# Starting the first item's products on half of the gathered rows: split first two blocks of batch 0 on the vector engine

A Trainium2 kernel in raw Bass, reviewed for correctness before it was run.

## The reference

~~~python
import numpy as np
import jax
import jax.numpy as jnp
def _softmax(x, axis=-1):
    return jax.nn.softmax(x, axis=axis)
def _gelu(x):
    return jax.nn.gelu(x, approximate=True)
def _silu(x):
    return jax.nn.silu(x)
def _sigmoid(x):
    return jax.nn.sigmoid(x)
def _layernorm(x, axis=-1, eps=1e-05):
    m = jnp.mean(x, axis=axis, keepdims=True)
    v = jnp.var(x, axis=axis, keepdims=True)
    return (x - m) / jnp.sqrt(v + eps)
def _scatter_add(tgt, idx, src, axis=0):
    return tgt.at[idx].add(src)
def _segment_sum(src, seg, n):
    return jax.ops.segment_sum(src, seg, n)
kernel_name = 'mk_gnn_preln_d2_gnn_r8_4fd009'
def setup_inputs(seed: int=0):
    np.random.seed(seed)
    _w = jnp.asarray
    def _rec_inputs():
        import jax
        import jax.numpy as jnp
        _gk = jax.random.key(seed)
        x = -0.0002117 + 1 * jax.random.normal(jax.random.fold_in(_gk, 1), (1250, 512), jnp.float32)
        _s = jax.random.randint(jax.random.fold_in(_gk, 2), (20000,), 0, 1250, jnp.int32)
        _d = jax.random.randint(jax.random.fold_in(_gk, 3), (20000,), 0, 1250, jnp.int32)
        _loop = jnp.arange(1250, dtype=jnp.int32)
        src = jnp.concatenate([_s, _d, _loop])
        dst = jnp.concatenate([_d, _s, _loop])
        _o = jnp.argsort(dst, stable=True)
        src = src[_o]
        dst = dst[_o]
        edge_attr_512 = -8.16379e-05 + 0.999858 * jax.random.normal(jax.random.fold_in(_gk, 12), (41250, 512), jnp.float32)
        return (x, src, dst, edge_attr_512)
    x, src, dst, edge_attr_512 = _rec_inputs()
    def _L0_gnn_setup():
        import jax, jax.numpy as jnp
        import numpy as np
        N_NODES = 6250
        N_EDGES = 50000
        IN_DIM = 512
        OUT_DIM = 512
        key = jax.random.key(seed)
        k1, k2, k3, k4 = jax.random.split(key, 4)
        x = jax.random.normal(k1, (N_NODES, IN_DIM), dtype=jnp.float32)
        edge_index = jax.random.randint(k2, (2, N_EDGES), 0, N_NODES, dtype=jnp.int64)
        W = jax.random.normal(k3, (OUT_DIM, IN_DIM), dtype=jnp.float32) / np.sqrt(IN_DIM)
        b = jax.random.normal(k4, (OUT_DIM,), dtype=jnp.float32) * 0.01
        return {'x': x, 'edge_index': edge_index, 'W': W, 'b': b}
    _L0_gnn_all = _L0_gnn_setup()
    _L0_gnn_in = {k: v for k, v in _L0_gnn_all.items() if k in ('W', 'b')}
    del _L0_gnn_all
    def _L1_gnn_setup():
        import jax, jax.numpy as jnp
        import numpy as np
        N_NODES = 2500
        N_EDGES = 25000
        N_SEG = 16
        EXTENT = 32
        N_PATHS = 64
        OP_SIZE = N_SEG * EXTENT
        key = jax.random.key(seed)
        k1, k2, k3, k4, k5, k6 = jax.random.split(key, 6)
        x_nodes = jax.random.normal(k1, (N_NODES, OP_SIZE), dtype=jnp.float32)
        x_edges = jax.random.normal(k2, (N_EDGES, OP_SIZE), dtype=jnp.float32)
        path_coeffs = jax.random.normal(k3, (N_PATHS,), dtype=jnp.float32)
        src = jax.random.randint(k4, (N_EDGES,), 0, N_NODES, dtype=jnp.int64)
        dst = jax.random.randint(k5, (N_EDGES,), 0, N_NODES, dtype=jnp.int64)
        path_indices = jax.random.randint(k6, (N_PATHS, 3), 0, N_SEG, dtype=jnp.int64)
        return {'x_nodes': x_nodes, 'x_edges': x_edges, 'path_coeffs': path_coeffs, 'src': src, 'dst': dst, 'path_indices': path_indices}
    _L1_gnn_all = _L1_gnn_setup()
    _L1_gnn_in = {k: v for k, v in _L1_gnn_all.items() if k in ('path_coeffs', 'path_indices')}
    del _L1_gnn_all
    return {'x': x, 'src': src, 'dst': dst, 'edge_attr_512': edge_attr_512, 'L0_gnn_W': _L0_gnn_in['W'], 'L0_gnn_b': _L0_gnn_in['b'], 'L1_gnn_path_coeffs': _L1_gnn_in['path_coeffs'], 'L1_gnn_path_indices': _L1_gnn_in['path_indices']}
def reference(x, src, dst, edge_attr_512, L0_gnn_W, L0_gnn_b, L1_gnn_path_coeffs, L1_gnn_path_indices):
    import jax
    import jax.numpy as jnp
    def _L0_gnn_ref(x, edge_index, W, b):
        import jax, jax.numpy as jnp
        import numpy as np
        N_NODES = 6250
        N_EDGES = 50000
        IN_DIM = 512
        OUT_DIM = 512
        n = x.shape[0]
        loops = jnp.arange(n, dtype=edge_index.dtype)
        row = jnp.concatenate([edge_index[0], loops])
        col = jnp.concatenate([edge_index[1], loops])
        deg = jax.ops.segment_sum(jnp.ones(row.shape[0], dtype=x.dtype), row, num_segments=n)
        dis = jax.lax.rsqrt(deg)
        norm = dis[row] * dis[col]
        h = x @ W.T + b
        out = jax.ops.segment_sum(norm[:, None] * h[row], col, num_segments=n)
        return jax.nn.relu(out)
    def _L1_gnn_ref(x_nodes, x_edges, path_coeffs, src, dst, path_indices):
        import jax, jax.numpy as jnp
        import numpy as np
        N_NODES = 2500
        N_EDGES = 25000
        N_SEG = 16
        EXTENT = 32
        N_PATHS = 64
        OP_SIZE = N_SEG * EXTENT
        n_nodes = x_nodes.shape[0]
        x1 = x_nodes[src].reshape(-1, N_SEG, EXTENT)
        x2 = x_edges.reshape(-1, N_SEG, EXTENT)
        i1, i2, i3 = (path_indices[:, 0], path_indices[:, 1], path_indices[:, 2])
        contrib = path_coeffs[None, :, None] * x1[:, i1, :] * x2[:, i2, :]
        edge_out = jnp.zeros((x2.shape[0], N_SEG, EXTENT), x_nodes.dtype).at[:, i3, :].add(contrib)
        out = jnp.zeros((n_nodes, OP_SIZE), x_nodes.dtype).at[dst].add(edge_out.reshape(-1, OP_SIZE))
        return out
    edge_index = jnp.stack([src, dst])
    h = jnp.maximum(_layernorm(x, axis=-1), 0.0)
    x = x + _L0_gnn_ref(h, edge_index, L0_gnn_W, L0_gnn_b)
    h = jnp.maximum(_layernorm(x, axis=-1), 0.0)
    x = x + _L1_gnn_ref(h, edge_attr_512, L1_gnn_path_coeffs, src, dst, L1_gnn_path_indices)
    return x
_drawn_inputs = setup_inputs
def setup_inputs(seed=0):
    import zlib
    import numpy as np
    out = dict(_drawn_inputs(seed))
    spreads = {}
    factors = {'L0_gnn_b': 7.841}
    for name, (base, spread) in spreads.items():
        noise = np.random.default_rng([zlib.crc32(name.encode()), seed]).standard_normal(out[name].shape)
        drawn = base * np.exp(spread * noise) if base else spread * noise
        out[name] = jnp.asarray(drawn.astype(out[name].dtype))
    for name, factor in factors.items():
        out[name] = (out[name] * factor).astype(out[name].dtype)
    return out
~~~

## The kernel before

This version passed the check below.

Parts that the change does not touch are left out, as marked.

~~~python
import concourse.bass as bass
from concourse import mybir
from contextlib import ExitStack
from itertools import count
def gnn_layers_kernel(nc, x, src, dst, edge_attr, W, bias, coeffs, paths, out):
    fp32, bf16, fp16 = mybir.dt.float32, mybir.dt.bfloat16, mybir.dt.float16
    i32, u32 = mybir.dt.int32, mybir.dt.uint32
    ALU, ACT, AX = mybir.AluOpType, mybir.ActivationFunctionType, mybir.AxisListType
    ds = bass.ds
    P = 128
    N, D = x.shape
    E = edge_attr.shape[0]
    NP = coeffs.shape[0]
    U = 32
    EPS = 1e-5
    C = -(-N // P)
    assert C % 2 == 0
    LAST = N - (C - 1) * P
    K = D // P
    S4 = 4
    M = P // S4
    NORMAL, LAST_ITEM = [7, 7, 7, 6], [7, 7, 6, 6]
    CUT = [[(0, 4), (0, 4), (0, 3), (0, 3)], [(4, 7), (4, 7), (3, 7), (3, 6)]]
    CUT_LAST = [[(0, 4), (0, 4), (0, 3), (0, 3)], [(4, 7), (4, 7), (3, 6), (3, 6)]]
    T = max(NORMAL)
    TI = sum(NORMAL)
    TB = sum(b - a for a, b in CUT[0])
    FULL = E // (P * TI)
    ITEMS = FULL + 1
    SIDES = S4 * ITEMS
    SF = S4 * FULL
    LAST_EDGE = FULL * P * TI
    TAIL = (E - LAST_EDGE) % P
    TR = LAST_ITEM[-1] - 1
    AT_LAST = FULL * TI
    AT_REST = AT_LAST + sum(LAST_ITEM[:-1])
    COLS = AT_REST + TR + 1
    assert (E - LAST_EDGE) // P + 1 == sum(LAST_ITEM) and TAIL > 0
    WINDOWS = N // M + 2
    PLACES = N // P + 2
    TOP = N + 2 * M - P
    FAR, STARTS, SPREADS, TURNS = SIDES, SIDES + ITEMS, SIDES + 2 * ITEMS, SIDES + 3 * ITEMS
    KEPT = SIDES + 4 * ITEMS
    PG = 11
    G = -(-NP // PG)
    BLOCKS = [(b * PG, min((b + 1) * PG, NP)) for b in range(G)]
    RING_Q = 3
    assert 2 * G % RING_Q == 0
    LATE = 14
    SURE = NP - LATE
    assert (G - 2) * PG < SURE < (G - 1) * PG
    TURN = 2 * G
    MIX_AT, MIX_END = {1: [G - 2], 2: [G - 1], G + 1: [0], G + 2: [1], 2 * G - 2: [2, 3]}, [G - 2, G - 1]
    MIX_LAST = {1: [G - 2], 2: [G - 1], G + 1: [0], G + 2: [1], G + 3: [2], 2 * G - 2: [3]}
    HOLD = [s for s in range(2 * G - 1) if s % G < G - 1 and s not in MIX_AT]
    HOLD_LAST = [s for s in HOLD if s < G]
    RING = 2 * T
    ROWS_A = 5
    LATER = 4
    DEG_A = 6
    CW = C * P
    AW = CW + M
    KW = C * M
    AWAY = 4096
    EXACT = 256
    EARLY = 3
    PARTS = 3
    AHEAD = 4
    NOWHERE = 8192
    BANK = 512
    SEGS = D // U
    EXTRA = 4
    WIDE = D + EXTRA * U
    PAIR = 512
    assert 2 * SEGS * SEGS <= PAIR and SEGS + EXTRA <= 2 * SEGS
    FIELDS = [3, 3, 2]
    WORDS = [-(-NP // 3), -(-NP // 3), LATE // 2]
    PACKS = [0, WORDS[0], WORDS[0] + WORDS[1], sum(WORDS), sum(WORDS) + WORDS[0]]
    PAUSES = [PG // 4, 3 * PG // 4]
# ... lines 80 to 84 left out
    SIDE_AT, LAST_AT = offsets(NORMAL), offsets(LAST_ITEM)
# ... lines 86 to 109 left out
    h2_dram = nc.dram_tensor("h2_rows", (N, WIDE), fp32).ap()
    def tiles_before(cut):
        return offsets([b - a for a, b in cut])
    ctx = ExitStack()
    with ctx:
        def sb(name, shape, dt):
            return ctx.enter_context(nc.sbuf_tensor(name, shape, dt))
        def sem(name):
            return ctx.enter_context(nc.semaphore(name))
# ... lines 119 to 216 left out
        S = sb("S", [P, NP * U], fp32)
# ... lines 218 to 242 left out
        psum = ctx.enter_context(nc.psum_tensor("psum", [P, 8 * BANK], fp32))
        ps = [psum[:, i * BANK:(i + 1) * BANK] for i in range(8)]
        key_sums = [psum[:, s * BANK:s * BANK + KW] for s in range(2)]
        MIX = G
        assert BANK // U >= PG and MIX < 8
        BANKS = 8 * BANK
# ... lines 249 to 280 left out
        def wait_rows(eng, landed, turn, n):
            for sem_of, tiles in zip(landed, (n // 2, n - n // 2)):
                eng.wait_ge(sem_of, turn * (16 * tiles) + 16 * tiles)
        def agg_bank(c):
            return c if c < AHEAD else 4 + c % 4
        def group(turn, s):
            return turn * TURN + TURN + s + 1
        def group_before(turn, s):
# ... lines 289 to 335 left out
        def _(sp):
# ... lines 337 to 347 left out
            def load(item, turn):
                for j in range(2):
                    at = tiles_before(CUT[j])
                    sp.wait_ge(multiplied, group_before(turn, j * G + G - 1))
                    if j:
                        wait_rows(sp, x1_in[0], turn, TB)
                    for s in range(S4):
                        if j == 0 and s == EARLY:
# ... lines 356 to 358 left out
                        sp.dma_start(to, edge_full[s][:, ds(item, 1), a * D:b * D].rearrange("p b n -> p (b n)")
                                     ).then_inc(x2_in[j], 16)
            def load_last(again, turn):
                for j in range(2):
                    at = tiles_before(CUT_LAST[j])
                    sp.wait_ge(multiplied, group_before(turn, j * G + G - 1))
                    if j:
                        wait_rows(sp, x1_last[0], again, tiles_before(CUT_LAST[0])[-1])
                    for s in range(S4):
                        a, b = CUT_LAST[j][s]
# ... lines 369 to 391 left out
        def _(pool):
# ... lines 393 to 411 left out
            def key_turn(item, window, turn, sizes):
# ... lines 413 to 426 left out
                for s in range(S4):
                    pool.wait_ge(hots_ready, turn * TI + (at[s + 1] if n == TI else TI))
                    pool.sem_inc(pool_steps, 1)
                    side = slice(at[s], at[s + 1])
                    nc.gpsimd.tensor_tensor(keys[:, side], keys_next[:, side], clamped[:, side], ALU.add).then_inc(keys_ready, 1)
                pool.wait_ge(keys_ready, turn * S4 + S4)
                pool.sem_inc(pool_steps, 1)
            with pool.Fori(0, ITEMS - 1) as item:
                item_turns(pool, item, turn_count, lambda w, turn, at: key_turn(item, w, turn, NORMAL))
# ... lines 436 to 444 left out
            def add_rows(turn):
                row = pool.snap(row_before, min_val=0, max_val=TOP)
                pool.wait_ge(out_added, turn * 16 + 16)
                pool.wait_ge(acc_ready, turn + 1)
                pool.sem_inc(pool_steps, 1)
                pool.dma_start(out[ds(row, P), :], acc[:, :], accum_op=ALU.add).then_inc(out_added, 16)
            def gather(j, tiles, landed):
                for t in tiles:
                    now = src_now[:, j * TB + t:j * TB + t + 1].bitcast(u32)
                    pool.indirect_dma_start(x1[:, j * TB + t, :], None, h2_dram[:, :],
                                            bass.IndirectOffsetOnAxis(ap=now, axis=0)).then_inc(landed, 16)
            def gather_turn(item, n_place, start, turn, cuts, landed):
                col = item * TI
                for j in range(2):
                    n = tiles_before(cuts[j])[-1]
                    pool.wait_ge(multiplied, group_before(turn, j * G))
                    pool.sem_inc(pool_steps, 1)
                    nc.gpsimd.tensor_copy(src_now[:, j * TB:j * TB + n], src_cols[:, ds(col, n)]).then_inc(idx_copied, 1)
                    col = col + n
                    pool.wait_ge(idx_copied, turn * 2 + j + 1)
                    pool.wait_ge(multiplied, group_before(turn, j * G + G - 1))
                    if j == 0:
                        pool.wait_ge(agg_summed, C)
                        pool.wait_ge(xs_stored, 16 * C)
                        for i in range(2):
                            pool.wait_ge(h2_stored[i], 16 * (C // 2))
                    pool.sem_inc(pool_steps, 1)
                    gather(j, range(0, n // 2), landed[j][0])
                    gather(j, range(n // 2, n), landed[j][1])
# ... lines 474 to 476 left out
            def gather_item(item, cuts, landed):
                start = pool.value_load(meta[0:1, ds(item + STARTS, 1)], min_val=0, max_val=TOP)
                placed_turns(pool, item, turn_count, lambda w, n, turn: gather_turn(item, n, start, turn, cuts, landed))
            with pool.Fori(0, ITEMS - 1) as item:
                gather_item(item, CUT, x1_in)
            gather_item(ITEMS - 1, CUT_LAST, x1_last)
            total = pool.snap(**all_placed(turn_count))
            pool.wait_ge(out_added, total * 16 + 16)
        @block.vector
        def _(dve):
# ... lines 487 to 491 left out
            def reduce_sides(to, columns, op):
                for s in range(S4):
                    nc.vector.tensor_reduce(by_item(to)[:, :, s], side_columns(columns, s), AX.X, op)
                    last = nc.vector.tensor_reduce(to[:, SF + s:SF + s + 1], last_columns(columns, s), AX.X, op)
                return last
            nc.vector.memset(dst_i, NOWHERE).then_inc(pads_set, 1)
            nc.vector.memset(src_i, 0).then_inc(pads_set, 1)
            nc.vector.memset(xs[96:P, C - 1, :], 0.0).then_inc(pads_set, 1)
            dve.wait_ge(iota_done, 1)
            nc.vector.tensor_copy(iota_h, iota_i[:, 0:KW]).then_inc(consts_ready, 1)
            nc.vector.tensor_scalar(shift_w[:, :], iota_i[:, 0:WINDOWS], float(M), None, ALU.mult).then_inc(consts_ready, 1)
            nc.vector.tensor_copy(iota_f[:, :], iota_i[:, 0:M]).then_inc(consts_ready, 1)
            nc.vector.tensor_copy(iota_p[:, :], iota_i[:, 0:P]).then_inc(items_ready, 1)
            dve.wait_ge(iota_done, 2)
            link(nc.vector.tensor_copy(lane[:, :], lane_i[:, :]))
            def merge_paths():
# ... lines 508 to 510 left out
                def answer(n):
                    dve.wait_ge(paths_summed, n)
                    dve.sem_inc(vector_steps, 1)
                dve.wait_ge(paths_in, 48)
                nc.vector.memset(ones, 1.0)
# ... lines 516 to 558 left out
                def lay(k, val):
                    return nc.vector.tensor_scalar(by_place[:, k * NP:(k + 1) * NP], across, spread, val, ALU.is_equal, ALU.mult)
                for k, val in enumerate((first_seg, i2, i3)):
                    lay(k, val)
# ... lines 563 to 585 left out
            last_item = [ap[:, AT_LAST:COLS].rearrange("p (i c) -> p i c", i=1) for ap in (src_cols, src_i)]
            for (to, cols), cuts, sizes in ((full_items, CUT, NORMAL), (last_item, CUT_LAST, LAST_ITEM)):
                first, n = offsets(sizes), 0
                for cut in cuts:
# ... lines 590 to 599 left out
            link(nc.vector.tensor_reduce(tmp_c[:, SIDES:SIDES + ITEMS],
                                         tmp_c[:, 0:SIDES].rearrange("p (i s) -> p i s", s=S4), AX.X, ALU.max))
            nc.vector.tensor_copy(meta[:, 0:SIDES], base_f[:, :])
            nc.vector.tensor_copy(meta[:, SIDES:SIDES + ITEMS], tmp_c[:, SIDES:SIDES + ITEMS]).then_inc(meta_ready, 1)
            dve.wait_ge(paths_summed, 5)
            nc.vector.tensor_copy(laid, ps[3][:, 0:5 * NP + 4 * EXTRA])
# ... lines 606 to 618 left out
            dve.wait_ge(countsT_init, C)
            dve.sem_inc(hots_ready, TI)
            turn_count = counter(dve, "dve_turn0")
            rows = [counter(dve, f"dve_row{s}") for s in range(S4)]
            def add_counts(s, half, used):
                row = dve.snap(rows[s], min_val=0, max_val=N)
                dve.wait_ge(hots_used, used)
                dve.wait_ge(counts_added, half + 1)
                to = countsT[:, :, ds(row, M)]
                nc.vector.tensor_tensor(to, key_sums[s % 2].rearrange("p (c n) -> p c n", n=M), to,
                                        ALU.add).then_inc(counts_added, 1)
            def key_hot_turn(item, window, turn, at, sizes):
                first = offsets(sizes)
                for s in range(S4):
                    dve.wait_ge(keys_ready, turn * S4 + (s + 1))
                    for t in range(sizes[s]):
                        n = first[s] + t
                        dve.wait_ge(hots_used, turn * TI + (n + 1 + TI - RING if n >= RING else min(n + 1 + RING, TI)))
                        if t >= ROWS_A:
                            nc.vector.tensor_scalar(row_hot[s % 2][:, t, :], iota_h[:, 0:P], src_row[:, ds(item * TI + n, 1)],
                                                    None, ALU.is_equal)
                        nc.vector.tensor_scalar(key_hot[:, n % RING, :], iota_h, keys[:, n:n + 1], None,
                                                ALU.is_equal).then_inc(hots_ready, 1 if n + 1 < first[-1] else TI - n)
                        if t == min(LATER, sizes[s] - 1):
                            add_counts((s - 1) % S4, turn * S4 + s, turn * TI + (TI + first[s]))
# ... lines 644 to 653 left out
            dve.wait_ge(degrees_ready, DEG_A)
            dve.sem_inc(multiplied, TURN)
            nc.vector.tensor_scalar(dis, deg, 1.0, None, ALU.mult).then_inc(var_ready, 1)
            nc.vector.tensor_reduce(deg_max, deg, AX.X, ALU.max).then_inc(deg_max_ready, 1)
# ... lines 658 to 661 left out
            def pack_paths():
                fields = [laid[0:1, k * NP:(k + 1) * NP] for k in range(4)]
                def words(k):
                    return packed[0:1, PACKS[k]:PACKS[k + 1]].rearrange("p (w f) -> p w f", f=1)
                def part(f, n=3):
                    return to_pack[0:1, 0:n * (len_of(n))].rearrange("p (w f) -> p w f", f=n)[:, :, f:f + 1]
                def len_of(n):
                    return WORDS[0] if n == 3 else WORDS[2]
                link(nc.vector.memset(to_pack[:, :], 0.0))
                link(nc.vector.scalar_tensor_tensor(to_pack[:, 0:NP], fields[1], float(2 * SEGS), fields[0], ALU.mult, ALU.add))
# ... lines 672 to 677 left out
                link(nc.vector.tensor_scalar(late, fields[3][:, SURE:NP], float(U), None, ALU.mult))
                for first, end in BLOCKS[1:]:
                    link(nc.vector.tensor_scalar(past, fields[3][:, SURE:NP], float(first), float(BANK - PG * U), ALU.is_ge, ALU.mult))
                    link(nc.vector.tensor_tensor(late, late, past, ALU.add))
                nc.vector.scalar_tensor_tensor(words(2), part(1, 2), float(BANKS), part(0, 2), ALU.mult, ALU.add)
# ... lines 683 to 686 left out
            def place_items():
# ... lines 688 to 695 left out
                for q in range(S4):
                    rows = slice(q * M, (q + 1) * M)
                    nc.vector.tensor_tensor(row_of[rows, :], by_side[rows, :, q], first[rows, :], ALU.subtract)
                link(nc.vector.tensor_copy(meta[:, STARTS:STARTS + ITEMS], first))
                for q in range(S4):
                    rows = slice(q * M, (q + 1) * M)
                    nc.vector.tensor_scalar(row_of[rows, :], row_of[rows, :], lane[rows, :], float(-q * M), ALU.add, ALU.add)
                link(nc.vector.tensor_copy(span_i, last))
                nc.vector.tensor_scalar(span_i, span_i, 7, None, ALU.arith_shift_right)
                link(nc.vector.tensor_scalar(far_i, meta[:, FAR:FAR + ITEMS], 5, None, ALU.arith_shift_right))
                nc.vector.tensor_scalar(last, span_i, 1.0, None, ALU.add)
                link(nc.vector.tensor_scalar(places_f, far_i, 1.0, None, ALU.add))
                nc.vector.tensor_copy(meta[:, SPREADS:SPREADS + ITEMS], last)
                nc.vector.tensor_tensor(meta[:, TURNS:TURNS + ITEMS], places_f, last, ALU.mult).then_inc(items_ready, 1)
            for c in range(C + 2):
                if c == C:
# ... lines 712 to 730 left out
            dve.load(extra, packed[0:1, PACKS[4]:PACKS[4] + 2 * EXTRA])
            extra_segs = [[dve.snap(extra[k * EXTRA + n], min_val=0, max_val=SEGS - 1) for n in range(EXTRA)] for k in range(2)]
            def combine_segments(c):
                s = c % 2
# ... lines 735 to 738 left out
                link(last)
                for n in range(EXTRA):
                    last = nc.vector.scalar_tensor_tensor(h2_segs[:, s, SEGS + n:SEGS + n + 1, :], h2_segs[:, s, ds(extra_segs[1][n], 1), :],
                                                          extra_coefs[1][:, n:n + 1], scaled_segs[:, n:n + 1, :], ALU.mult, ALU.add)
                last.then_inc(extra_ready, 1)
            for c in range(C):
                dve.wait_ge(y_ready, c + 1)
                nc.vector.tensor_tensor(xs[:, c, :], xs[:, c, :], y[:, c % 2, :], ALU.add).then_inc(xs_ready, 1)
                dve.wait_ge(xs_ready, 5 * c + 1)
                nc.vector.bn_stats(stats2, xs[:, c, :]).then_inc(xs_ready, 1)
                dve.wait_ge(xs_ready, 5 * c + 2)
                nc.vector.bn_aggr(mv2, stats2).then_inc(xs_ready, 1)
                dve.wait_ge(xs_ready, 5 * c + 3)
                if c >= 2:
                    dve.wait_ge(h2_ready, c - 1)
                nc.vector.tensor_scalar(rs2[:, c % 2, 0:1], mv2[:, 1:2], EPS, None, ALU.add).then_inc(var_ready, 1)
                if c >= 1:
                    combine_segments(c - 1)
                dve.wait_ge(root_ready, c + 3)
                nc.vector.reciprocal(rs2[:, c % 2, 0:1], rs2[:, c % 2, 0:1]).then_inc(xs_ready, 1)
                dve.wait_ge(xs_ready, 5 * c + 4)
                nc.vector.tensor_scalar(rs2[:, c % 2, 1:2], mv2[:, 0:1], rs2[:, c % 2, 0:1], -1.0, ALU.mult,
                                        ALU.mult).then_inc(xs_ready, 1)
            combine_segments(C - 1)
            turn_count = counter(dve, "dve_turn1")
            words = [dve.alloc_register(f"pairs_{n}") for n in range(WORDS[0])]
            dve.wait_ge(items_ready, 2)
            kept_n = dve.value_load(n_kept, min_val=SURE, max_val=NP)
            dve.load(words, packed[0:1, PACKS[0]:PACKS[1]])
            for first in range(0, WORDS[0], len(extra)):
                thirds = extra[0:min(len(extra), WORDS[0] - first)]
                dve.load(thirds, packed[0:1, PACKS[3] + first:PACKS[3] + first + len(thirds)])
                for n, third in enumerate(thirds):
                    dve.reg_alu(third, third, PAIR * PAIR, ALU.mult)
                    dve.reg_alu(words[first + n], words[first + n], third, ALU.add)
            def segment(p, which):
                r = dve.alloc_register(f"segment{next(unpacked)}")
                word, field = words[p // FIELDS[0]], p % FIELDS[0]
                below = PAIR ** field * (2 * SEGS if which else 1)
                if below > 1:
                    dve.reg_alu(r, word, below, ALU.python_divide)
                    word = r
                if which == 0 or field < FIELDS[0] - 1:
                    dve.reg_alu(r, word, SEGS if which else 2 * SEGS, ALU.python_mod)
                return dve.snap(r, donate=True, min_val=0, max_val=SEGS - 1 + (0 if which else EXTRA))
            def product(s, first, tiles, p):
                a, b = segment(p, 0), segment(p, 1)
                return nc.vector.tensor_tensor(q[s % RING_Q][:, 0:tiles, p % PG:p % PG + 1, :], x1_segs[:, first:first + tiles, ds(a, 1), :],
                                               x2_segs[:, first:first + tiles, ds(b, 1), :], ALU.mult)
            def late_products(s, first, tiles, p, end):
                if p < end:
                    with dve.If(kept_n > p):
                        late_products(s, first, tiles, p + 2, end)
                        for m in range(p, min(p + 2, end)):
                            product(s, first, tiles, m)
            def product_slot(turn, s, block, first, tiles):
                if block == G - 2:
                    with dve.If(kept_n > BLOCKS[-1][0]):
                        dve.wait_ge(summed, group(turn, s + 1 - RING_Q))
                        dve.sem_inc(vector_steps, 1)
                        late_products(s + 1, first, tiles, *BLOCKS[-1])
                dve.wait_ge(summed, group(turn, s - RING_Q))
                dve.sem_inc(vector_steps, 1)
                if block == G - 2:
                    late_products(s, first, tiles, SURE, BLOCKS[block][1])
                for p in range(BLOCKS[block][0], min(BLOCKS[block][1], SURE)):
                    last = product(s, first, tiles, p)
                    if p % PG in PAUSES:
                        cell = (2 * s + PAUSES.index(p % PG)) * (M // 2)
                        nc.vector.memset(pause[:, cell:cell + M // 2], 0.0)
                last.then_inc(multiplied, 2 if block == G - 2 else 1)
            def product_turn(again, turn, next_item):
                for j in range(2):
                    n = tiles_before(CUT[j])[-1]
                    wait_rows(dve, x1_in[j], turn, n)
                    dve.wait_ge(x2_in[j], turn * (16 * S4) + 16 * S4)
                    for g in range(G - 1):
                        product_slot(turn, j * G + g, g, j * TB, n)
                        if j and g == 0:
                            many_next = item_turn_count(next_item)
                return many_next
            def product_last(again, turn):
                for j in range(2):
                    n = tiles_before(CUT_LAST[j])[-1]
                    wait_rows(dve, x1_last[j], again, n)
                    dve.wait_ge(x2_last[j], again * (16 * (S4 + j)) + 16 * (S4 + j))
                    for g in range(G - 1):
                        product_slot(turn, j * G + g, g, j * TB, n)
            def item_turn_count(item):
                return dve.value_load(meta[0:1, TURNS + item:TURNS + item + 1], min_val=1, max_val=WINDOWS * PLACES)
            many = item_turn_count(0)
            for item in range(ITEMS):
                with dve.Fori(0, many) as again:
                    turn = dve.snap(turn_count, min_val=0, max_val=ITEMS * WINDOWS * PLACES - 1)
                    if item < ITEMS - 1:
                        many_next = product_turn(again, turn, item + 1)
                    else:
                        product_last(again, turn)
                    dve.reg_add(turn_count, turn_count, 1)
                many = many_next
            total = dve.snap(**all_placed(turn_count))
            dve.wait_ge(rows_back, 16)
            dve.wait_ge(mixed, total + 1)
            dve.sem_inc(vector_steps, 1)
            nc.vector.tensor_tensor(acc[:, :], ps[MIX], acc[:, :], ALU.add).then_inc(rows_complete, 1)
        @block.scalar
        def _(act):
            act.wait_ge(pads_set, 3)
            for to, edges in zip(by_column(src_i), by_partition(src)):
                act.dma_start(to, edges).then_inc(idx_in, 16)
            act.dma_start(bias_b, bias.rearrange("(a n) -> a n", a=1).broadcast_to([P, D])).then_inc(small_in, 16)
            act.wait_ge(zeros_set, 2)
            for c in range(C):
                nc.scalar.activation(countsT[:, c, :], acc[:, 0:1].broadcast_to([P, AW]), ACT.Copy).then_inc(countsT_cleared, 1)
            act.wait_ge(ident_done, 1)
            act.wait_ge(countsT_cleared, C)
            for c in range(C):
                nc.scalar.activation(countsT[:, c, c * P:(c + 1) * P], ident, ACT.Copy).then_inc(countsT_init, 1)
            for k in range(K):
                act.wait_ge(w_transposed, k + 1)
                nc.scalar.activation(wT[:, k, :], ps[4 + k % 2], ACT.Copy).then_inc(wT_ready, 1)
            act.wait_ge(var_ready, 1)
            nc.scalar.activation(rstd, rstd, ACT.Sqrt).then_inc(root_ready, 1)
            act.wait_ge(norm_ready, 1)
            act.wait_ge(meta_ready, 1)
            act.wait_ge(consts_ready, 4)
            act.wait_ge(zeros_set, 2)
            turn_count = counter(act, "act_turn0")
            def save_features(c):
                act.wait_ge(hw_summed, c + 1)
                to = hw[:, c, :] if isinstance(c, int) else hw[:, ds(c, 1), :].rearrange("p c d -> p (c d)")
                nc.scalar.activation(to, ps[7], ACT.Copy).then_inc(hw_saved, 1)
            def normalise(c):
                act.wait_ge(h1_transposed, c + 1)
                nc.scalar.activation(h1, xs[:, ds(c, 1), :].rearrange("p c d -> p (c d)"), ACT.Relu,
                                     bias=shift[:, ds(c, 1)], scale=rstd[:, ds(c, 1)]).then_inc(h1_ready, 1)
            def save_transposed(c):
                act.wait_ge(h1_transposed, c + 2)
                act.wait_ge(hw_summed, c + 1)
                nc.scalar.activation(h1T, ps[6], ACT.Copy).then_inc(h1T_ready, 1)
            def row_hot_turn(item, window, turn, sizes):
                first = offsets(sizes)
                for s in range(S4):
                    act.wait_ge(hots_used, turn * TI + (SIDE_AT[S4 - 1] if s == 0 else TI + first[s - 1]))
                    n = min(ROWS_A, sizes[s])
                    for t in range(n):
# ... lines 885 to 914 left out
            def store_rows(c):
                rows = P if c < C - 1 else LAST
                act.wait_ge(extra_ready, c + 1)
                act.dma_start(h2_dram[c * P:c * P + rows, :], h2[0:rows, c % 2, :]).then_inc(h2_stored[c % 2], 16)
            for c in range(C):
                rows = P if c < C - 1 else LAST
                act.wait_ge(agg_summed, c + 1)
                nc.scalar.activation(y[:, c % 2, :], ps[agg_bank(c)], ACT.Relu, scale=dis[:, c:c + 1]).then_inc(y_ready, 1)
# ... lines 923 to 935 left out
            act.load(slots, packed[0:1, PACKS[2]:PACKS[3]])
            act.sem_inc(a_chain1, 4)
            act.wait_ge(items_ready, 2)
            turn_count = counter(act, "act_turn1")
            def place_sums(item, window, n, turn):
                v, late, shift_by, away = (place_tmp[:, i:i + 1] for i in range(4))
                def chain(step):
                    act.wait_ge(p_chain, turn * 6 + step)
                    act.sem_inc(scalar_steps, 1)
                nc.scalar.activation(v, row_of[:, ds(item, 1)], ACT.Identity, bias=shift_w[:, ds(window, 1)])
                nc.scalar.activation(shift_by, shift_w[:, ds(n * (P // M), 1)], ACT.Relu, bias=over[:, ds(item, 1)]).then_inc(p_chain, 1)
# ... lines 947 to 965 left out
            def destinations(cut, j, sizes, turn):
                at, first = tiles_before(cut), offsets(sizes)
                hots = hot[:, j * TB:j * TB + at[-1], :]
                for s in range(len(cut)):
                    for t in range(*cut[s]):
# ... lines 971 to 975 left out
            def save(block):
                for p in range(*BLOCKS[block]):
                    if p < SURE:
                        sums = ps[block][:, (p % PG) * U:(p % PG + 1) * U]
                    else:
                        n = p - SURE
                        sums = psum[:, ds(unpack(act, slots[n // 2], n % 2, 2, BANKS), U)]
                    last = nc.scalar.activation(S[:, p * U:(p + 1) * U], sums, ACT.Copy, scale=coef[:, p:p + 1])
                last.then_inc(saved, 1)
            def save_late(turn):
                act.wait_ge(summed, group_before(turn, 2 * G - 1))
                save(G - 2)
                save(G - 1)
# ... lines 989 to 992 left out
            def sum_turn(item, window, n_place, turn, cuts, sizes):
                distances(item, window, turn, sum(sizes))
                act.wait_ge(summed, group_before(turn, G - 1))
                destinations(cuts[0], 0, sizes, turn)
                save_late(turn)
# ... lines 998 to 1000 left out
                for block in range(G - 2):
                    act.wait_ge(summed, group(turn, G + block))
                    save(block)
            act.wait_ge(summed, TURN)
            nc.scalar.activation(place[:, :], acc[:, 0:P], ACT.Copy)
            save(G - 3)
            with act.Fori(0, ITEMS - 1) as item:
                placed_turns(act, item, turn_count, lambda w, n, turn: sum_turn(item, w, n, turn, CUT, NORMAL))
            placed_turns(act, ITEMS - 1, turn_count, lambda w, n, turn: sum_turn(ITEMS - 1, w, n, turn, CUT_LAST, LAST_ITEM))
            total = act.snap(**all_placed(turn_count))
            save_late(total)
        @block.tensor
        def _(pe):
            pe.wait_ge(zeros_set, 2)
            pe.sem_inc(counts_added, 1)
            pe.sem_inc(h1_transposed, 1)
            pe.sem_inc(h1T_ready, 1)
            nc.tensor.matmul(ps[7], acc[:, 0:P], acc[:, :], start=True, stop=True).then_inc(hw_summed, 1)
            nc.tensor.matmul(key_sums[1], acc[:, 0:P], acc[:, 0:KW], start=True, stop=True).then_inc(hots_used, TI)
# ... lines 1020 to 1059 left out
            def count_turn(turn, sizes):
                first = offsets(sizes)
                for s in range(S4):
                    pe.wait_ge(rows_ready, turn * S4 + (s + 1))
                    pe.wait_ge(counts_added, turn * S4 + (s + 1))
                    for t in range(sizes[s]):
                        n = first[s] + t
                        pe.wait_ge(hots_ready, turn * TI + (n + 1 + TI))
                        nc.tensor.matmul(key_sums[s % 2], row_hot[s % 2][:, t, :], key_hot[:, n % RING, :], start=(t == 0),
                                         stop=(t == sizes[s] - 1)).then_inc(hots_used, 1 if n + 1 < first[-1] else TI - n)
            with pe.Fori(0, C) as item:
                transpose_features(item)
# ... lines 1072 to 1081 left out
            pe.wait_ge(deg_max_known, 1)
            largest = pe.value_load(deg_max_i[0:1, :], min_val=0, max_val=E + 1)
            def aggregate(counts, features):
                def add(c, m):
                    for rhs in features:
                        last = nc.tensor.matmul(ps[agg_bank(c)], counts[:, m, c * P:(c + 1) * P], rhs[m],
                                                start=(m == 0 and rhs is features[0]),
                                                stop=(m == C - 1 and rhs is features[-1]))
                    return last
                for m in range(C):
                    pe.wait_ge(parts_in[2], m + 1)
# ... lines 1093 to 1110 left out
            for g in range(G):
                last = nc.tensor.matmul(ps[g], zeros_b[:, 0:P], zeros_b[:, :], start=True, stop=True)
            last.then_inc(summed, TURN)
            nc.tensor.matmul(ps[MIX], zeros_b[:, 0:P], zeros_b[:, :], start=True, stop=True)
            pe.wait_ge(items_ready, 2)
            pe.wait_ge(paths_ready, 1)
            kept_n = pe.value_load(n_kept, min_val=SURE, max_val=NP)
            segs = [pe.alloc_register(f"segs_{n}") for n in range(WORDS[1])]
            pe.load(segs, packed[0:1, PACKS[1]:PACKS[2]])
            for i in range(2):
                pe.wait_ge(x1_in[0][i], 16 * (TB // 2))
            for n in range(12):
                nc.tensor.matmul(ps[7][0:M, 0:COLS], iota_f[:, :], dst_rel, start=True, stop=True)
            def mix(g, turn):
                if g == 0:
                    pe.wait_ge(acc_ready, turn + 1)
                    nc.tensor.matmul(ps[MIX], zeros_b[:, 0:P], zeros_b[:, :], start=True, stop=True)
                for p in range(*BLOCKS[g]):
                    at = unpack(pe, segs[p // 3], p % 3, 3, D)
                    last = nc.tensor.matmul(ps[MIX][:, ds(at, U)], place[:, :], S[:, p * U:(p + 1) * U], start=False, stop=True,
# ... lines 1131 to 1133 left out
            def sum_slot(turn, s, cut):
                j, at = s // G, tiles_before(cut)
                pe.wait_ge(multiplied, group(turn, s))
                if s == 0:
                    pe.wait_ge(saved, turn * G + 3)
                def add(s):
                    n = BLOCKS[s % G][1] - BLOCKS[s % G][0]
                    for t in range(max(b - a for a, b in cut)):
                        for side, (a, b) in enumerate(cut):
                            if t < b - a:
                                k = at[side] + t
                                last = nc.tensor.matmul(ps[s % G][side * M:(side + 1) * M, 0:n * U], hot[:, j * TB + k, :],
                                                        q[s % RING_Q][:, k, 0:n, :].rearrange("p n u -> p (n u)"),
                                                        start=(j == 0 and t == 0), stop=(j == 1 and t == b - a - 1))
                    return last
                if s % G < G - 2:
                    add(s).then_inc(summed, 1)
                else:
                    with pe.If(kept_n > BLOCKS[-1][0]):
                        add(s + 1)
                    add(s).then_inc(summed, 2)
            def hold_clock():
                for n in range(4):
# ... lines 1157 to 1168 left out
            with pe.Fori(0, ITEMS - 1) as item:
                product_turns(pe, item, turn_count, lambda again, turn: sum_turn(turn, CUT, MIX_AT, HOLD))
            product_turns(pe, ITEMS - 1, turn_count, lambda again, turn: sum_turn(turn, CUT_LAST, MIX_LAST, HOLD_LAST))
            total = pe.snap(**all_placed(turn_count))
            for g in MIX_END:
                pe.wait_ge(saved, total * G + (g - G + 4))
                mix(g, total)
_INS = ["x", "src", "dst", "edge_attr_512", "L0_gnn_W", "L0_gnn_b", "L1_gnn_path_coeffs", "L1_gnn_path_indices"]
def kernel(**inputs):
# ... lines 1178 to 1183 left out
    for name in _INS:
        a = _np.ascontiguousarray(inputs[name])
        arrays[f"in_{name}"] = a
        args.append(nc.dram_tensor(f"in_{name}", a.shape, _mybir.dt.from_np(a.dtype), kind="ExternalInput").ap())
    n, d = arrays["in_x"].shape
    args.append(nc.dram_tensor("out_0", (n + 64, d), _mybir.dt.float32, kind="ExternalOutput").ap())
# ... lines 1190 to 1193 left out
~~~

## The change

For the first item, the vector engine no longer waits for all fourteen gathered row tiles before it multiplies. `product_first` runs blocks 0 and 1 on the first seven tiles as soon as their gathers land. It then runs the same two blocks on the other seven tiles and signals `multiplied` once per block. The remaining blocks and the second batch go on as before, through the shared `second_batch`, so the first gathers overlap with arithmetic.

~~~diff
--- before.py
+++ after.py
@@ -780,11 +780,11 @@
                     word = r
                 if which == 0 or field < FIELDS[0] - 1:
                     dve.reg_alu(r, word, SEGS if which else 2 * SEGS, ALU.python_mod)
                 return dve.snap(r, donate=True, min_val=0, max_val=SEGS - 1 + (0 if which else EXTRA))
-            def product(s, first, tiles, p):
+            def product(s, first, tiles, p, at=0):
                 a, b = segment(p, 0), segment(p, 1)
-                return nc.vector.tensor_tensor(q[s % RING_Q][:, 0:tiles, p % PG:p % PG + 1, :], x1_segs[:, first:first + tiles, ds(a, 1), :],
+                return nc.vector.tensor_tensor(q[s % RING_Q][:, at:at + tiles, p % PG:p % PG + 1, :], x1_segs[:, first:first + tiles, ds(a, 1), :],
                                                x2_segs[:, first:first + tiles, ds(b, 1), :], ALU.mult)
             def late_products(s, first, tiles, p, end):
                 if p < end:
                     with dve.If(kept_n > p):
@@ -806,33 +806,57 @@
                     if p % PG in PAUSES:
                         cell = (2 * s + PAUSES.index(p % PG)) * (M // 2)
                         nc.vector.memset(pause[:, cell:cell + M // 2], 0.0)
                 last.then_inc(multiplied, 2 if block == G - 2 else 1)
+            def item_turn_count(item):
+                return dve.value_load(meta[0:1, TURNS + item:TURNS + item + 1], min_val=1, max_val=WINDOWS * PLACES)
+            def second_batch(turn, next_item):
+                n = tiles_before(CUT[1])[-1]
+                wait_rows(dve, x1_in[1], turn, n)
+                dve.wait_ge(x2_in[1], turn * (16 * S4) + 16 * S4)
+                for g in range(G - 1):
+                    product_slot(turn, G + g, g, TB, n)
+                    if g == 0:
+                        many_next = item_turn_count(next_item)
+                return many_next
+            def product_first(again, turn, next_item):
+                half = TB // 2
+                dve.wait_ge(x2_in[0], turn * (16 * S4) + 16 * S4)
+                for first, tiles in ((0, half), (half, TB - half)):
+                    dve.wait_ge(x1_in[0][1 if first else 0], turn * (16 * tiles) + 16 * tiles)
+                    for s in range(2):
+                        dve.wait_ge(summed, group(turn, s - RING_Q))
+                        dve.sem_inc(vector_steps, 1)
+                        for p in range(*BLOCKS[s]):
+                            last = product(s, first, tiles, p, first)
+                            if p % PG in PAUSES:
+                                cell = (2 * s + PAUSES.index(p % PG)) * (M // 2)
+                                nc.vector.memset(pause[:, cell:cell + M // 2], 0.0)
+                        if first:
+                            last.then_inc(multiplied, 1)
+                for g in range(2, G - 1):
+                    product_slot(turn, g, g, 0, TB)
+                return second_batch(turn, next_item)
             def product_turn(again, turn, next_item):
-                for j in range(2):
-                    n = tiles_before(CUT[j])[-1]
-                    wait_rows(dve, x1_in[j], turn, n)
-                    dve.wait_ge(x2_in[j], turn * (16 * S4) + 16 * S4)
-                    for g in range(G - 1):
-                        product_slot(turn, j * G + g, g, j * TB, n)
-                        if j and g == 0:
-                            many_next = item_turn_count(next_item)
-                return many_next
+                n = tiles_before(CUT[0])[-1]
+                wait_rows(dve, x1_in[0], turn, n)
+                dve.wait_ge(x2_in[0], turn * (16 * S4) + 16 * S4)
+                for g in range(G - 1):
+                    product_slot(turn, g, g, 0, n)
+                return second_batch(turn, next_item)
             def product_last(again, turn):
                 for j in range(2):
                     n = tiles_before(CUT_LAST[j])[-1]
                     wait_rows(dve, x1_last[j], again, n)
                     dve.wait_ge(x2_last[j], again * (16 * (S4 + j)) + 16 * (S4 + j))
                     for g in range(G - 1):
                         product_slot(turn, j * G + g, g, j * TB, n)
-            def item_turn_count(item):
-                return dve.value_load(meta[0:1, TURNS + item:TURNS + item + 1], min_val=1, max_val=WINDOWS * PLACES)
             many = item_turn_count(0)
             for item in range(ITEMS):
                 with dve.Fori(0, many) as again:
                     turn = dve.snap(turn_count, min_val=0, max_val=ITEMS * WINDOWS * PLACES - 1)
                     if item < ITEMS - 1:
-                        many_next = product_turn(again, turn, item + 1)
+                        many_next = (product_turn if item else product_first)(again, turn, item + 1)
                     else:
                         product_last(again, turn)
                     dve.reg_add(turn_count, turn_count, 1)
                 many = many_next
~~~

## The check

The check is the build for the chip, then a run in the instruction-level simulator with its race detector on. The run must end, and the outputs must be finite and agree with the reference within bounds. The ways it can end:

A. it passes
B. a data race: two accesses to the same memory (SBUF, PSUM or DRAM) that nothing orders, a PSUM bank conflict among them
C. a semaphore race: a wait that different increments can meet, or an increment or clear that is not ordered with a wait and can change what the wait sees
D. deadlock or hang: instructions wait on each other for ever, whether the build finds the cycle, the simulator stops, or the run times out
E. NaN or inf turns up in an output or on the way
F. wrong values: finite, but they differ from the reference by more than the check allows
G. a read of memory that was never written or still holds another tile's data, or an access out of bounds
H. the build refuses the kernel: no space, an operand or instruction that the hardware rules do not allow, or a check of the builder such as low-precision accumulation
I. the chip stops the program with an error

## The review, before the run

**Constants.** `G` = 6, `TURN` = 12, `RING_Q` = 3, `TB` = 14 and `half` = 7. `BLOCKS[0]` and `BLOCKS[1]` are (0,11) and (11,22), both below `SURE` = 50. `PAUSES` is [2, 8].

**Gather waits: safe.** `gather(j, range(0, n // 2), landed[j][0])` gives each half-semaphore 7·16 = 112 per turn. The new waits ask for `turn * 112 + 112`, the same values as `wait_rows`. The first half reads x1 tiles 0–6 while DMAs may still fill 7–13, which are disjoint. The next turn's gathers wait for `multiplied` of slot 5, after both halves.

**x2: safe.** All four sides are awaited before any product.

**Counts on `multiplied`: safe.** Only the second half increments, once for s=0 and once for s=1. The last p of each block has `p % PG` = 10, so `last` is the final product. PE sees slots 0 and 1 in order, then the unchanged slots.

**The q ring: safe.** The halves write `at:at + tiles` = 0:7 and 7:14 of the same buffer. At turn t, s=0 needs `summed` ≥ 12t+10 and s=1 needs ≥ 12t+11. PE's start value is 12, and its previous slot 10 adds 2.

**Deadlock: none found.** The s=1 wait now comes before slot 0's increment, but it needs only PE's previous slot 10. That slot needs products already issued and `saved` values from the previous turn. The extra `vector_steps` increments have no visible waiter.

**Indices and build.** The product arithmetic is unchanged and shapes stay in bounds. `item_turn_count` is defined before it is used. Segment registers are requested per product as before, with 22 more products' worth of code.

**The pause tile: least trustworthy.** In the old code each slot has its own cells: `cell = (2 * s + PAUSES.index(p % PG)) * (M // 2)`. Within one turn no cell is written twice. Across turns, slot s waits for `summed` of a slot after its own previous use, and PE reached that through `multiplied`. So the rewrite is ordered.

`product_first` uses the same formula in both passes. For s=0, columns 0:16 and 16:32 are set in the first half and again in the second. For s=1, columns 32:48 and 48:64 are likewise written twice.

Nothing visible orders the pairs:
- The first pass has no completion increment, because `then_inc` sits under `if first:`.
- The wait on `x1_in[0][1]` concerns gathers that do not depend on these memsets.
- The repeated wait on `summed` is already met by the previous turn's work.
- `dve.sem_inc(vector_steps, 1)` is not waited on. The Trainium skill's PSUM page says that a sequencer-only increment is not a completion signal.

This is a write-after-write on one engine with only program order between the two. The values are equal zeros, so the output cannot suffer. The question is whether the detector accepts program order here.

The kernel suggests that it does not. `act.wait_ge(countsT_cleared, C)` makes ScalarE wait for its own clears before overwriting them. `link(nc.vector.memset(to_pack[:, :], 0.0))` precedes another DVE write of `to_pack`. The per-slot pause cells would have little point if one cell could be rewritten freely. No visible DVE or ACT code rewrites bytes without such a wait. PE does so in its dummy matmuls, but PE is a different case.

The Trainium skill's VectorE page states that the DRAIN does not protect a same-engine read-after-write. It does not settle write-after-write, so some doubt remains.

**Numerics and NaN.** Every q element PE reads is still written before `multiplied` rises.

Chances: A 30, B 61, C 2, D 2, E 1, F 1, G 1, H 2, I 0.

Forecast: B.

## The result

The version failed with a data race.

~~~text
RaceCondition: Single-core race (core 0)
WRITE(pause) without proper synchronization with prior op WRITE(pause) which is DVE instruction #818, but this WRITE is only synchronized with DVE instructions through #814.
Prior Instruction I-2251 : DVE Memset out=[dt.float32@pause_set:[[384, 128], [1, 16]]] mode=Const constant=0 
Current Instruction I-2633 : DVE Memset out=[dt.float32@pause_set:[[384, 128], [1, 16]]] mode=Const constant=0 
~~~

## The repair

A later version passed the same check. Against the failing version:

~~~diff
--- before.py
+++ after.py
@@ -823,19 +823,19 @@
                 dve.wait_ge(x2_in[0], turn * (16 * S4) + 16 * S4)
                 for first, tiles in ((0, half), (half, TB - half)):
                     dve.wait_ge(x1_in[0][1 if first else 0], turn * (16 * tiles) + 16 * tiles)
                     for s in range(2):
                         dve.wait_ge(summed, group(turn, s - RING_Q))
                         dve.sem_inc(vector_steps, 1)
                         for p in range(*BLOCKS[s]):
                             last = product(s, first, tiles, p, first)
                             if p % PG in PAUSES:
-                                cell = (2 * s + PAUSES.index(p % PG)) * (M // 2)
+                                cell = (2 * (s * G + G - 1 if first else s) + PAUSES.index(p % PG)) * (M // 2)
                                 nc.vector.memset(pause[:, cell:cell + M // 2], 0.0)
                         if first:
                             last.then_inc(multiplied, 1)
                 for g in range(2, G - 1):
                     product_slot(turn, g, g, 0, TB)
                 return second_batch(turn, next_item)
             def product_turn(again, turn, next_item):
                 n = tiles_before(CUT[0])[-1]
                 wait_rows(dve, x1_in[0], turn, n)
~~~

## Why

**The fault.** `product_first` runs blocks 0 and 1 twice per turn, once for tiles 0–6 and once for tiles 7–13. Both passes use `cell = (2 * s + PAUSES.index(p % PG)) * (M // 2)`, which does not depend on `first`. With `M // 2` = 16, s=0 writes columns 0:16 and 16:32 of `pause`, and s=1 writes 32:48 and 48:64. All four ranges are written in the first pass and again in the second.

The old code ran each of these slots once per turn. Between a cell's write in one turn and the next lay a chain: `multiplied` from DVE, a wait in PE, `summed` from PE, a wait in DVE. Inside one turn of `product_first` that chain is missing:

- The first pass increments nothing from its products or memsets, because `last.then_inc(multiplied, 1)` stands under `if first:`, where `first` is 0.
- The second pass waits for `summed` at 12t+10 and 12t+11. The first pass already waited for the same values, so nothing newer is learned. At t=0 they are met by PE's own `last.then_inc(summed, TURN)`.
- The second pass's wait on `x1_in[0][1]` concerns gathers released by the previous turn's `multiplied`, or at t=0 by start-up work such as `dve.sem_inc(multiplied, TURN)`, all of it issued before these memsets.
- `dve.sem_inc(vector_steps, 1)` is waited on nowhere in the printed code.

So at the second memset DVE holds no proof that the first has finished. The tool says this: the prior write is DVE instruction #818, and DVE is synchronized only through #814. The four numbers after #814 fit the products for p = 0, 1, 2 and then the memset for p = 2 at s=0, provided that register operations are not numbered. The access pattern shows no offset, which fits cell 0.

**The repair.** One line changes:

`cell = (2 * (s * G + G - 1 if first else s) + PAUSES.index(p % PG)) * (M // 2)`

The conditional covers the whole sum, so the second pass uses slot 5 for s=0 and slot 11 for s=1. Their cells are columns 160:192 and 352:384, inside the row of 384 that the message shows. No other printed line writes there. `product_slot` is called only for slots 0–4 and 6–10, and `late_products`, which does the work of slots 5 and 11, has no memset.

Across turns the new cells are ordered. The second-pass memsets precede the product that increments `multiplied`. PE waits for that, and the next turn waits for `summed` of the previous turn's slot 10.

This is a cure: the overlapping bytes are gone, no wait was dropped, and the spacing memsets remain. The splits of `q` and `x1`, the gather waits, `second_batch` and the moved `item_turn_count` are not themselves at fault. They stand unchanged in the version that passed.

**Not settled.** The message does not name the trip of the loop. The tool stopped at one pair, so no run shows the other three reported; by the code they have the same defect.

## On a chip

Probably only the checker objects: both writes store the constant 0, so either order leaves the same bytes, and no printed line reads `pause`. This rests on the code; the Trainium skill's VectorE page reports a same-engine read after a write as unsafe without a semaphore, but does not settle two writes.

## The review in hindsight

The review found the fault before the run. The deciding step was to apply the unchanged `cell` formula to both passes, giving the same column ranges twice. It then tested every wait between the passes for whether it carried news of the first memsets. Its reading of the surrounding code, where DVE and ACT wait before rewriting their own bytes, tipped the forecast towards a checker that does not accept program order.

One small inaccuracy: it says that the repeated wait on `summed` "is already met by the previous turn's work". At turn 0 there is no previous turn, and PE's starting `last.then_inc(summed, TURN)` meets it. The conclusion is the same.

It left 30 for a pass because it could not tell whether the detector accepts program order on one engine for two equal writes. The run answers that it does not for this pair on the vector engine.

## What to carry to other kernels

When a loop body is split into several passes, list every buffer it writes and check that each index contains the new pass variable; here `q` was given the tile offset and the scratch tile `pause` was not. This race detector refused a rewrite by the vector engine with no wait in between that covers the first write, even though both writes store the same constant. A repeated wait for a value already met, or an increment that only later passes make and that nothing has waited for yet, proves nothing about the pass just issued.
